# A change to a kernel

A Trainium2 kernel in raw Bass. Each change is traced through the code before it is run; then its result is given, and at the end why.

## The inputs

From the reference program:

~~~python
kernel_name = 'mk_pixart_seq_d4_seqx_r4_d05e4d'
~~~

The reference program's inputs, by name, type and shape:

~~~text
x: float32 [2, 1024, 256]
ctx_1024: float32 [2, 64, 256]
cond_1024: float32 [2, 256]
L0_xcond_Wq: float32 [256, 256]
L0_xcond_bq: float32 [256]
L0_xcond_Wkv: float32 [256, 512]
L0_xcond_bkv: float32 [512]
L0_xcond_Wp: float32 [256, 256]
L0_xcond_bp: float32 [256]
L0_xcond_Wss_q: float32 [256, 512]
L0_xcond_bss_q: float32 [512]
L0_xcond_Wss_kv: float32 [256, 512]
L0_xcond_bss_kv: float32 [512]
L1_xcond_ln_gamma: float32 [256]
L1_xcond_ln_beta: float32 [256]
L1_xcond_Wq: float32 [256, 256]
L1_xcond_Wk: float32 [256, 256]
L1_xcond_Wv: float32 [256, 256]
L1_xcond_router_W: float32 [768, 3]
L1_xcond_router_b: float32 [3]
L1_xcond_e_w1: float32 [3, 768, 512]
L1_xcond_e_b1: float32 [3, 512]
L1_xcond_e_w2: float32 [3, 512, 256]
L1_xcond_e_b2: float32 [3, 256]
L1_xcond_gate_w1: float32 [768, 256]
L1_xcond_gate_b1: float32 [256]
L1_xcond_gate_w2: float32 [256, 256]
L1_xcond_gate_b2: float32 [256]
L1_xcond_out_w: float32 [256, 256]
L1_xcond_out_b: float32 [256]
L2_xcond_W_mod: float32 [256, 1536]
L2_xcond_b_mod: float32 [1536]
L2_xcond_W_qkv: float32 [256, 768]
L2_xcond_b_qkv: float32 [768]
L2_xcond_W_proj: float32 [256, 256]
L2_xcond_b_proj: float32 [256]
L2_xcond_W_qc: float32 [256, 256]
L2_xcond_b_qc: float32 [256]
L2_xcond_W_kvc: float32 [256, 512]
L2_xcond_b_kvc: float32 [512]
L2_xcond_W_cproj: float32 [256, 256]
L2_xcond_b_cproj: float32 [256]
L2_xcond_W_mlp1: float32 [256, 1024]
L2_xcond_b_mlp1: float32 [1024]
L2_xcond_W_mlp2: float32 [1024, 256]
L2_xcond_b_mlp2: float32 [256]
L3_xcond_w_ada: float32 [256, 2304]
L3_xcond_b_ada: float32 [2304]
L3_xcond_w_qkv: float32 [256, 768]
L3_xcond_b_qkv: float32 [768]
L3_xcond_w_so: float32 [256, 256]
L3_xcond_b_so: float32 [256]
L3_xcond_w_q: float32 [256, 256]
L3_xcond_b_q: float32 [256]
L3_xcond_w_kv: float32 [256, 512]
L3_xcond_b_kv: float32 [512]
L3_xcond_w_co: float32 [256, 256]
L3_xcond_b_co: float32 [256]
L3_xcond_w_m1: float32 [256, 2048]
L3_xcond_b_m1: float32 [2048]
L3_xcond_w_m2: float32 [1024, 256]
L3_xcond_b_m2: float32 [256]
~~~

## The kernel

This version passes the check below. Parts that the changes do not touch are left out, as marked.

~~~python
from contextlib import ExitStack
import numpy as np
import concourse.bass as bass
import concourse.mybir as mybir
F32 = mybir.dt.float32
F32R = mybir.dt.float32r
ALU = mybir.AluOpType
ACT = mybir.ActivationFunctionType
X = mybir.AxisListType.X
P = 128
D = 256
KC = D // P
B = 2
L = 1024
T = L // P
NB = 2
TB = T // NB
# ... lines 18 to 21 left out
S = 64
# ... lines 23 to 65 left out
YT_ORDER = {1: 0, 4: 1, 7: 2}
N_ROW = 8
R_G_A, R_G_SA, R_G_CA, R_BP0, R_B_A, R_BCP, R_B_SA, R_B_CA = range(N_ROW)
def turns_before(m):
    return sum(2 * T * p + T * half + 9 < m for p in range(NP) for half in range(2))
TAIL = UNITS - LEAD
TAIL_KEY = 2 * TAIL + turns_before(UNITS)
def key_entries(p, half):
    return 2 * max(0, 2 * T * p + T * half + 10 - LEAD) + 2 * p + half + 1
def key_bank(n):
    k = n - TAIL_KEY
    spare = [4 + (TAIL_KEY + i + 2) % 3 for i in range(3)] + [1, 3]
    return 4 + (n + 2) % 3 if k < 0 else spare[k % 5]
def bursts_of(n):
    u = n % (2 * T)
    if n < 4 or u == 4:
        return ()
    return {5: (n - 5,), 6: (n - 5,), 7: (n - 5, n - 4)}.get(u, (n - 4,))
def bursts_at_end(n):
    first = (NP - 1) * T
    return {2 * first + 2: (first - 1,), 2 * first + 4: (), 2 * first + 6: (first, first + 1)}.get(n, (n // 2 - 2,))
def build(nc, out, g):
    es = ExitStack()
    with es:
        base = (nc.sbuf_base + 63) // 64 * 64
        top = [base]
        def at(name, shape, dt, offset):
            return nc.alloc_sbuf_tensor_at(name, shape, dt, offset=offset)
        def keep(name, shape, dt=F32):
            size = int(np.prod(shape[1:])) * 4
            o = top[0]
            top[0] = o + (size + 31) // 32 * 32
            return at(name, shape, dt, o)
        def region(size):
            o = top[0]
            top[0] += size
            return o
        def sem(name):
            return es.enter_context(nc.semaphore(name))
        ident = keep("ident", [P, P])
        head_mask = keep("head_mask", [P, HC])
        ones_ctx = keep("ones_ctx", [P, 32])
        ones_win = keep("ones_win", [P, 2, 32])
        ones_pair = keep("ones_pair", [P, 2 * HD])
        parity = keep("parity", [P, 2])
# ... lines 111 to 116 stand in the diff
        vb3 = keep("vb3", [P, D])
        rb = keep("rb", [P, E])
        colT = keep("colT", [P, N_COL])
        mod2 = keep("mod2", [P, B, N_MC])
        kT2 = keep("kT2", [P, 3, KC, B, S])
        v_ctx2 = keep("v_ctx2", [P, B, 3, HC, 32])
        kw2 = keep("kw2", [P, B, KC, S + E])
        N_VW = E * RH + D + E
        vw2 = keep("vw2", [P, B, N_VW])
        rc2 = keep("rc2", [P, B, E])
        x = keep("x", [P, 3 * TB, D])
        s_silu = at("s_silu", [P, KC, 32], F32, top[0])
        s_cond = at("s_cond", [P, KC, 32], F32, top[0] + 256)
        hTlo = at("hTlo", [P, NB, KC, BLK], F32R, top[0])
        hT = keep("hT", [P, NB, KC, BLK])
        s_st = at("s_st", [P, 16], F32, top[0])
        st = keep("st", [P, NB, TB, 6])
        mv = keep("mv", [P, NB, TB, 2])
        ve = keep("ve", [P, NB, TB])
        rstd = keep("rstd", [P, NB, TB])
        mx = keep("mx", [P, 2, H])
        mm = keep("mm", [P, 2, 2, T])
        mhl = keep("mhl", [P, 2, 2, 2, 2, T // 2], F32R)
        mmq = keep("mmq", [P, 2, 2, T // 2])
        mxT = keep("mxT", [2 * T, 2, P], F32R)
        filler = keep("filler", [P, BLK], F32R)
        row_of = keep("row_of", [P, B * N_ROW], F32R)
        row_hl = keep("row_hl", [P, D], F32R)
        fr = keep("fr", [P, 2, TB, 4])
        r1m = keep("r1m", [P, NB, TB])
        rm = keep("rm", [P, NB, TB])
        RA = region(40 * 1024 + 64)
        RC1 = region(34 * 1024)
        RC2 = region(24 * 1024)
        RF = region(48 * 1024)
        assert top[0] <= nc.sbuf_usable_end, (top[0], nc.sbuf_usable_end)
        K1 = 1024
        def weights(start, items):
            made, o = [], start
            for name, shape in items:
                made.append(at(name, shape, F32, o))
                o += (int(np.prod(shape[1:])) * 4 + 31) // 32 * 32
            return made, o
        (wq0, wp0, w1, w2, wv2, wg1, wg2, wout, wqk2), e0 = weights(RA, [
            ("wq0", [P, KC, D]), ("wp0", [P, KC, D]), ("w1", [P, E, KC, RH]),
# ... lines 162 to 281 left out
        ring_ready, ring_read, hi_ready, lo_ready, full_done, full_ready = (sem(n) for n in (
            "ring_ready", "ring_read", "hi_ready", "lo_ready", "full_done", "full_ready"))
        st_ready, st_read, pv2_done, acc_read, mt_ready = (sem(n) for n in (
            "st_ready", "st_read", "pv2_done", "acc_read", "mt_ready"))
# ... lines 286 to 331 left out
        def _(sp):
            sp.dma_start(s_ctx[:, :], g["ctx_1024"].rearrange("b s d -> (b s) d")).then_inc(ctx_ld, 16)
            sp.dma_start(ident[:, :], g["c_ident"]).then_inc(ident_ld, 16)
# ... lines 335 to 396 left out
        def _(pe):
# ... lines 398 to 406 left out
            for v in range(3):
                for c in range(KC):
                    ins = pe.transpose(ps[:, 1 + v, c * P:(c + 1) * P], s_xh[:, v, c * P:(c + 1) * P], ident[:, :])
            ins.then_inc(set_pe, 1)
            pe.wait_ge(s_q_ld, 16)
            for i in range(KC):
                for j in range(KC):
                    ins = pe.transpose(ps[:, 6, (j * KC + i) * P:(j * KC + i + 1) * P], s_q1[:, i, j * P:(j + 1) * P], ident[:, :])
# ... lines 415 to 418 left out
            pe.transpose(ps[:, 0, 0:N_COL], s_rows[0:N_COL, :], ident[0:N_COL, 0:N_COL]).then_inc(set_pe, 1)
# ... lines 420 to 454 left out
            def as_columns(bank, r, w512):
                for q in range(4):
                    n = 32 * sum(w.shape[2] > P * q for w in w512)
                    ins = pe.transpose(ps[:, bank, q * P:q * P + n], s_mrow[r][0:n, q * P:(q + 1) * P], ident[0:n, 0:n])
# ... lines 459 to 502 left out
            for c in range(KC):
                ins = pe.transpose(ps[0:64, 0, c * P:(c + 1) * P], s_cols[:, c, :], ident[:, :])
            ins.then_inc(set_pe, 1)
            pe.wait_ge(set_dve, 8)
            for b in range(B):
# ... lines 508 to 511 left out
                def ln(i, k, bank=None, b=b):
                    bank = 4 * k if bank is None else bank
                    for t in range(TB):
                        pe.wait_ge(xhat_ready, b * 2 * N_LN * TB + (2 * i + k) * TB + t + 1)
                        for c in range(KC):
                            ins = pe.transpose(ps[:, bank + c, t * P:(t + 1) * P], xhat[:, TB * k + t, c * P:(c + 1) * P], ident[:, :])
# ... lines 518 to 522 left out
                def residual(i, k, bank=None, whole=False):
                    bank = 4 * k if bank is None else bank
                    for c in range(KC):
                        if not whole or c == 0:
                            pe.wait_ge(yT_ready, b * 12 + 2 * (2 * YT_ORDER[i] + k) + (KC if whole else c + 1))
                        for t in range(TB):
                            turned = yT7[:, c, :] if (i, k) == (7, 1) else yT[:, k, c, :]
                            ins = pe.transpose(ps[:, bank + t // 2, t % 2 * D + c * P:t % 2 * D + (c + 1) * P],
                                               turned[:, t * P:(t + 1) * P], ident[:, :])
                            if c == KC - 1 and t % 2:
                                ins.then_inc(y_turned, 1)
# ... lines 534 to 547 left out
                def context_attention(i, norm, col, wq, step, w):
# ... lines 549 to 559 left out
                    def turn_maxima(k):
                        pe.wait_ge(cm_read, t0 + 2 * (k + 1))
                        for t in range(TB):
                            ins = pe.transpose(ps[:, 6 * k, t * P:(t + 1) * P], mxw[:, TB * k + t, :], ident[:, :])
# ... lines 564 to 661 left out
                def turn_evidence(k):
                    pe.wait_ge(p1_ready, b * NB + k + 1)
                    pe.sem_inc(passed, 1)
                    for t in range(TB):
                        ins = pe.transpose(ps[:, 2 + 3 * k, t * P:(t + 1) * P], p1[:, k, t, :, :].rearrange("p a s -> p (a s)"), ident[:, :])
# ... lines 667 to 684 left out
                def turn_logits(k):
# ... lines 686 to 689 left out
                    for t in range(TB):
                        ins = pe.transpose(ps[:, 3, t * P:(t + 1) * P], lg[:, t, :], ident[:, :])
# ... lines 692 to 757 left out
                for n in range(2, 2 * MC + 2):
# ... lines 759 to 794 left out
                    elif n == 17:
                        residual(1, 0, bank=2, whole=True)
                    elif n == 20:
                        ln(2, 0, bank=2)
                def values(k, tiles=range(TB), steps=range(KC)):
                    pe.wait_ge(hT_ready, b * 2 * N_HT + 2 * (4 + k + 1))
                    for t in tiles:
                        for c in steps:
                            ins = pe.matmul(ps[:, 2 + 2 * k + t // 2, t % 2 * D:(t % 2 + 1) * D], hT[:, k, c, t * P:(t + 1) * P],
                                            wv2[:, c, :], start=c == 0, stop=c == KC - 1)
                    if tiles[-1] == TB - 1 and steps[-1] == KC - 1:
# ... lines 806 to 809 left out
                residual(1, 1)
# ... lines 811 to 855 left out
                def turn_maxima(p, half):
                    bank = take_key()
                    pe.wait_ge(mt_ready, b * 2 * NP + 2 * p + half + 1)
                    pe.transpose(ps[0:2 * T, bank, 0:P], mhl[:, p % 2, half, :, :, :].rearrange("p e i t -> p (e i t)").bitcast(F32), ident[:, :]).then_inc(st_ready, 1)
# ... lines 860 to 881 left out
                def finish(p):
                    bank = take()
                    pe.wait_ge(acc_read, b * NP + p + 1)
                    for j in range(TB):
                        ins = pe.transpose(ps[:, bank, j * P:(j + 1) * P], accS[:, p % 2, j * P:(j + 1) * P], ident[:, :])
# ... lines 887 to 895 left out
                for n in range(-LEAD, TAIL):
                    (p, u), m = divmod(n, 2 * T), n + LEAD
                    q, at_m = divmod(m, 2 * T)
                    if n >= 0:
                        if n == 0:
                            pe.wait_ge(gates_ready, b + 1)
                        elif n == 1:
                            pe.wait_ge(full_ready, b * 4 + 4)
                        elif n == 6 * T:
                            pe.wait_ge(fill_ld, b * N_FILL + N_FILL)
                        if u % T == 0:
                            pe.wait_ge(mrow_ld[u // T], (b * NP + p + 1) * N_MROW)
                        key_scores(p, u, 0)
                    if m == 0:
                        pe.wait_ge(first_ld, b * N_FIRST + N_FIRST)
                    elif m == TB:
                        pe.wait_ge(fill_ld, b * N_FILL + N_SPR // 2)
                    elif m == T:
                        pe.wait_ge(spread_ld[0], b * (first + 2 * N_SPR) + first)
                    elif m == 9:
                        pe.wait_ge(full_ready, b * 4 + 2)
                        turn_maxima(0, 0)
                    elif at_m == 0:
                        pe.wait_ge(spread_ld[q % 3], loads[q])
                    query_scores(q, at_m)
                    left, right = slice(0, 2 * P), slice(2 * P, BLK)
                    if m < 6:
                        values(1, (1 + m // 2,), (m % 2,))
                    elif m == 6:
                        pe.wait_ge(full_ready, b * 4 + 1)
                        full_step(4, left)
                    elif m == 7:
                        full_step(4, right)
                        full_step(5, left)
                    elif m == 8:
                        full_step(5, right)
                    elif m == 9:
                        pe.wait_ge(st_read, b * N_KEY + 1)
                        full_step(6, left)
                    elif m == 10:
                        full_step(6, right)
                    elif m == 11:
                        full_step(7, left)
                        pe.wait_ge(v_ready, b * 3 + 2)
                        for j in range(3):
                            o = N_ROW * b + R_G_A + j
                            ins = pe.matmul(ps[:, 4 + j // 2, j % 2 * D:(j % 2 + 1) * D], row_of[:, o:o + 1].broadcast_to([P, P]), row_hl[:, :], start=True, stop=True)
# ... lines 943 to 953 stand in the diff
                    if at_m == 9 and 1 <= q < NP:
                        turn_maxima(q, 0)
                    elif at_m == 1 and 1 <= q <= NP:
                        turn_maxima(q - 1, 1)
                    if u == 13 and p >= 1:
                        finish(p - 1)
                for n in range(TAIL, UNITS, 2):
                    p, u = divmod(n, 2 * T)
                    if u % T == 0:
                        pe.wait_ge(mrow_ld[u // T], (b * NP + p + 1) * N_MROW)
                    for i in range(2):
                        for j in range(2):
                            key_scores(p, u + j, i)
                    for w in bursts_at_end(n):
                        for i in range(2):
                            weigh_values(w, i)
                    if n == TAIL:
                        turn_maxima(NP - 1, 1)
                    if u == 12:
                        finish(p - 1)
                for w in (UNITS // 2 - 2, UNITS // 2 - 1):
                    for i in range(2):
                        weigh_values(w, i)
                finish(NP - 1)
                assert uses == [N_RING] and keys == [N_KEY]
                for k in range(NB):
                    pe.wait_ge(ring_read, b * N_RING + N_RING)
                    for c in range(KC):
                        for t in range(TB):
                            ins = pe.transpose(ps[:, 4 * k + c, t * P:(t + 1) * P], xhat[:, TB * k + t, c * P:(c + 1) * P], ident[:, :])
                        ins.then_inc(ot_turned, 1)
                pe.wait_ge(rc1_ld, b * 9 * 16 + 9 * 16)
                pe.wait_ge(gates_in, b * 3 + 3)
                h0 = b * 2 * N_HT + 12
                projection(R_B_A, 0, wproj, hT, 2, (None, (hT_ready, h0 + 1), (hT_ready, h0 + 2)))
                projection(R_B_A, 1, wproj, hT, 6, (None, (hT_ready, h0 + 3), (hT_ready, h0 + 4)))
                context_attention(1, 3, 8, wqc, 3, wcp)
                TERMS = ((0, 0), (1, 0), (0, 1))
                n0 = b * 2 * NC_HID
                def hidden_features(k, m, terms=TERMS):
                    for wp, sp in terms:
                        for c in range(KC):
                            if m == 0 and sp == 1:
                                pe.wait_ge(hs_lo, b * NB * KC + k * KC + c + 1)
                            if m == 0 and (wp, sp) == (0, 0):
# ... lines 999 to 1015 left out
                for k in range(NB):
                    for m in range(NC_HID + 2):
# ... lines 1018 to 1027 left out
                        if k == 1 and m == 4:
                            residual(4, 0, bank=4, whole=True)
# ... lines 1030 to 1060 left out
                def window_turn_maxima(k):
                    pe.wait_ge(wt_read, u0 + TB * KC * (k + 1))
                    for t in range(TB):
                        ins = pe.transpose(ps[:, 2 - 2 * k, t * P:(t + 1) * P], mxw[:, TB * k + t, :], ident[:, :])
# ... lines 1065 to 1111 left out
                residual(4, 1)
# ... lines 1113 to 1152 left out
                def top_turn(t):
# ... lines 1154 to 1156 left out
                    for half in range(2):
                        if half and t:
                            pe.wait_ge(to_ready, t0 + t)
                        for j in range(4):
                            ins = pe.transpose(ps[:, 2 + half, j * P:(j + 1) * P], prob3[:, (t + 2) % 3, (4 * half + j) * P:(4 * half + j + 1) * P], ident[:, :])
# ... lines 1162 to 1167 left out
                def top_turn_outputs(t):
                    pe.wait_ge(to_ready, t0 + t + 1)
                    for c in range(KC):
                        ins = pe.transpose(ps[:, 2, c * P:(c + 1) * P], o_tok[:, t % 2, c * P:(c + 1) * P], ident[:, :])
# ... lines 1172 to 1264 left out
                for n in range(NC_HID, 2 * NC_HID + 2):
# ... lines 1266 to 1269 left out
                    if n == NC_HID + 2:
                        residual(7, 0, bank=2)
# ... lines 1272 to 1283 left out
                if b + 1 < B:
                    pe.wait_ge(qT_ready, (b + 1) * 2 * N_Q + 1)
                    residual(7, 1, bank=2)
                else:
                    residual(7, 1, bank=4)
        @block.scalar
        def _(act):
# ... lines 1291 to 1334 left out
            for b in range(B):
# ... lines 1336 to 1341 left out
                            return act.activation(dst, ps[:, bank + c, :], ACT.Copy)
                        table, scale, bias = cols
                        return affine(dst, ps[:, bank + c, :], table[:, scale + c:scale + c + 1], table[:, bias + c:bias + c + 1])
                    def high(c):
                        return hs1[:, k, c, :] if i == 1 else hs[:, k, 0, c, :] if i == 4 else hs3[k][:, c, :]
                    if i in (4, 7):
                        for c in range(KC):
                            evict(high(c), c).then_inc(hs2_hi if i == 4 else hs3_hi, 1)
                    for c in range(KC):
                        evict(hT[:, k, c, :], c).then_inc(hT_ready, 1)
                    if i == 1:
                        for c in range(KC):
                            ins = evict(high(c), c)
                        ins.then_inc(hs1_hi, 1)
                def query(i, k, col, bank=None, b=b):
                    bank = 4 * k + 2 if bank is None else bank
                    for c in range(KC):
                        act.wait_ge(q_done, b * 4 * N_Q + 2 * (2 * i + k) + c + 1)
                        ins = affine(qT[:, k, c, :], ps[:, bank + c, :], 1.0, colT[:, col + c:col + c + 1])
                    ins.then_inc(qT_ready, 1)
                def residual(k, bank, scale, bias, dst=yT):
                    for c in range(KC):
                        affine(dst[:, c, :] if dst is yT7 else dst[:, k, c, :], ps[:, bank + c, :], mod[:, scale + c:scale + c + 1],
                               bias[:, c:c + 1]).then_inc(yT_ready, 1)
                def context_attention(i, norm, norm_cols, col, next_ln, cols):
                    h0, u0 = b * 2 * NB + NB * i, b * 2 * N_CU + N_CU * i
                    def maxima(k):
                        act.wait_ge(cm_turned, h0 + k + 1)
                        act.activation(maxT[:, k, :], ps[:, 6 * k, :], ACT.Copy).then_inc(maxT_ready, 1)
                    def exp(u):
                        act.wait_ge(cs_ready, u0 + u + 1)
                        if u >= 2:
                            act.wait_ge(cpv_done, u0 + u - 1)
                        for r in range(0, 4, 2):
                            act.activation(ctxT[:, u % 2, r:r + 2, :], ps[:, r:r + 2, :], ACT.Exp, scale=QK_SCALE).then_inc(cs_exp, 1)
                    if i == 0 and b > 0:
                        query(i, 1, col, 6)
                    else:
                        ln(norm, 0, norm_cols)
                        query(i, 0, col)
                        ln(norm, 1, norm_cols)
                        query(i, 1, col)
                    maxima(0)
                    exp(0)
                    exp(1)
# ... lines 1387 to 1392 stand in the diff
                    act.wait_ge(p1_sub, b * NB + k + 1)
                    act.activation(p1[:, k, :, 0, :], p1[:, k, :, 0, :], ACT.Exp, scale=L1_SCALE).then_inc(p1_exp, 1)
                def evidence_turned(k):
                    act.wait_ge(p1_turned, b * NB + k + 1)
                    act.activation(p1T[:, k, :], ps[:, 2 + 3 * k, :], ACT.Copy).then_inc(p1T_hi, 1)
                def logits_exp(k):
                    act.wait_ge(lg_sub, b * NB + k + 1)
                    act.activation(lg[:, :, 0:E], lg[:, :, 0:E], ACT.Exp).then_inc(lg_exp, 1)
                def gate_hidden(k):
                    act.wait_ge(g1_done, b * NB + k + 1)
                    for m in range(KC):
                        ins = act.activation(g1[k][:, m, :], ps[:, 6 - 4 * k + m, :], ACT.Silu, bias=mod[:, M_HB + MC + m:M_HB + MC + m + 1])
                    ins.then_inc(g1_ready, 1)
                def gate(k):
                    act.wait_ge(g2_done, b * NB + k + 1)
                    for m in range(KC):
                        ins = act.activation(gT[:, k, m, :], ps[:, 2 + m, :], ACT.Sigmoid, bias=colT[:, C_GB2 + m:C_GB2 + m + 1])
                    ins.then_inc(gT_ready, 1)
                n0 = b * NB * MC
                evidence_exp(0)
                evidence_turned(0)
                gate_hidden(0)
                for n in range(NB * MC):
                    m = n % MC
                    act.wait_ge(h1_done, n0 + n + 1)
                    if n >= 4:
                        act.wait_ge(w2_done, n0 + n - 3)
                    for dst in (rhi[n % 4][:, :], ring[:, n % 4, :]):
                        ins = act.activation(dst, ps[:, n % 2, :], ACT.Silu, bias=mod[:, M_HB + m:M_HB + m + 1])
                    ins.then_inc(h1_act, 1)
                    if n == 1:
                        ln(1, 1, (colT, C_GAMMA, C_BETA))
                    elif n == 2:
                        logits_exp(0)
                        evidence_exp(1)
                    elif n == 4:
                        evidence_turned(1)
                    elif n == 5:
                        logits_exp(1)
                    elif n == 8:
                        gate_hidden(1)
                    elif n == 11:
                        gate(0)
                    elif n == 13:
                        gate(1)
                    elif n == 20:
                        ln(2, 0, (mod, M_SC_A, M_SH_A), 2)
                u0 = b * N_RING
                keys, turned = [0], {}
                def high_part(qk, k, bank):
                    col = (C_BQ2, C_BK2)[qk]
                    affine(dense[2 * qk][:, k * BLK:(k + 1) * BLK], ps[:, bank, :], 1.0, colT[:, col:col + 1]).then_inc(hi_ready, 1)
                for qk in range(2):
                    act.wait_ge(full_done, b * 6 + qk + 1)
                    high_part(qk, 0, 2 * qk)
                ln(2, 1, (mod, M_SC_A, M_SH_A))
                def next_key():
                    n = keys[0]
                    keys[0] += 1
                    act.wait_ge(st_ready, b * N_KEY + n + 1)
                    return key_bank(n)
                def maximum_rows(half):
                    act.activation(mxT[:, half, :], ps[0:2 * T, next_key(), 0:P], ACT.Copy).then_inc(st_read, 1)
                def probabilities(n, i):
                    bank = next_key()
                    if n % 2 == 0 and i == 0 and n >= 8:
                        act.wait_ge(pv2_done, b * T * NP + n // 2 - 3)
                    act.activation(pt[:, n % 8, i * 512:(i + 1) * 512], ps[:, bank, :], ACT.Exp, scale=QK_SCALE).then_inc(st_read, 1)
                def outputs(p):
                    act.wait_ge(pv2_done, b * T * NP + T * p + T)
                    if p >= 2:
                        act.wait_ge(ring_ready, u0 + turned[p - 2])
                    act.activation(accS[:, p % 2, :], ps[:, 7, :], ACT.Copy).then_inc(acc_read, 1)
                def full_part(qk, k, bank):
                    col = (C_BQ2, C_BK2)[qk] + 1
                    affine(full[qk][:, k, :], ps[:, bank, :], 1.0, colT[:, col:col + 1]).then_inc(full_ready, 1)
                act.wait_ge(ring_ready, u0 + 1)
                high_part(1, 1, 1)
                act.wait_ge(ring_ready, u0 + 2)
                high_part(0, 1, 3)
                act.wait_ge(full_done, b * 6 + 4)
                full_part(0, 0, 7)
                full_part(1, 0, 6)
                act.wait_ge(v_done, b * NB + NB)
                act.wait_ge(v2_clear, b + 1)
                for j in range(2):
# ... lines 1479 to 1484 stand in the diff
                act.activation(gates[:, 2, :], ps[:, 5, 0:D], ACT.Copy).then_inc(gates_ready, 1)
                act.wait_ge(full_done, b * 6 + 6)
                full_part(0, 1, 7)
                full_part(1, 1, 6)
                scored = 2
                for n in range(-LEAD, UNITS):
                    (p, u), m = divmod(n, 2 * T), n + LEAD
                    q, at_m = divmod(m, 2 * T)
                    if m < UNITS:
                        scored += 1
                    if 0 <= n < TAIL:
                        probabilities(n, 0)
                        probabilities(n, 1)
                    elif n >= TAIL and n % 2:
                        for i in range(2):
                            for unit in (n - 1, n):
                                probabilities(unit, i)
                    if at_m == 9 and 1 <= q < NP:
                        maximum_rows(0)
                    elif at_m == 1 and 1 <= q <= NP:
                        maximum_rows(1)
                    if u == 3 and p >= 1:
                        outputs(p - 1)
                    if u == 13 and p >= 1:
                        scored += 1
                        turned[p - 1] = scored
                outputs(NP - 1)
                for k in range(NB):
                    for c in range(KC):
                        act.wait_ge(ot_turned, b * NB * KC + k * KC + c + 1)
                        act.activation(hT[:, k, c, :], ps[:, 4 * k + c, :], ACT.Copy).then_inc(hT_ready, 1)
                context_attention(1, 3, None, C_BQC, 4, (mod, M_SC_M, M_SH_M))
                n0 = b * NB * NC_HID
                def mlp_out(done, k, scale, bias):
                    act.wait_ge(done, n0 + k * NC_HID + NC_HID)
                    residual(k, 4 + 2 * k, scale, bias)
                for n in range(NB * NC_HID):
                    act.wait_ge(h2_done, n0 + n + 1)
                    if n >= 4:
                        act.wait_ge(w22_done, n0 + n - 3)
                    m = n % NC_HID
                    for dst in (gelus[0], gelu):
                        ins = act.activation(dst[:, n % 4, :], ps[:, n % 4, :], ACT.Gelu_apprx_tanh, bias=colT[:, C_BM1 + m:C_BM1 + m + 1])
                    ins.then_inc(h2_ready, 1)
                    if n == 5:
                        ln(4, 1, (mod, M_SC_M, M_SH_M), 6)
                    if n == NC_HID + 1:
                        mlp_out(w22_done, 0, M_G_M, mod[:, M_BG + 2:M_BG + 2 + KC])
                    if n == NC_HID + 7:
                        ln(5, 0, (mod, M3_SC_SA, M3_SH_SA), 4)
                mlp_out(w22_done, 1, M_G_M, mod[:, M_BG + 2:M_BG + 2 + KC])
                def window_queries_keys(k):
                    for m in range(KC):
                        act.wait_ge(qk3_done, b * NB * 4 + 4 * k + m + 1)
                        affine(qT[:, k, m, :], ps[:, 4 * k + m, :], 1.0, colT[:, C_BQ3 + m:C_BQ3 + m + 1])
                    for m in range(KC):
                        act.wait_ge(qk3_done, b * NB * 4 + 4 * k + KC + m + 1)
                        for odd in range(2):
                            ins = affine(kp3[:, k, odd, m, :], ps[:, 4 * k + KC + m, :], parity[:, odd:odd + 1], bk3[:, odd, m:m + 1])
                    ins.then_inc(qk3_ready, 1)
                window_queries_keys(0)
                ln(5, 1, (mod, M3_SC_SA, M3_SH_SA))
                u0 = b * N_UNIT
                def window_maxima(k):
                    act.wait_ge(wm_turned, b * NB + k + 1)
                    act.activation(maxW[:, k, :], ps[:, 2 - 2 * k, :], ACT.Copy).then_inc(maxW_ready, 1)
                def window_exp(u):
                    act.wait_ge(ws_ready, u0 + u + 1)
                    if u >= 2:
                        act.wait_ge(wpv_done, u0 + u - 1)
                    act.activation(wprobT[:, u % 2, :, :].rearrange("p (r o) q -> p r (o q)", o=2), ps[:, 4:8, 0:2 * P], ACT.Exp, scale=QK_SCALE).then_inc(wp_exp, 1)
                t0 = b * T
                def top_copy(t):
                    act.wait_ge(ts_ready, t0 + t + 1)
                    if t >= 3:
# ... lines 1560 to 1565 stand in the diff
                    if u == 7:
                        window_maxima(1)
                    elif u == 11:
                        ln(6, 0, (mod, M3_SC_CA, M3_SH_CA), 0)
                    elif u == 12:
                        query(2, 0, C_BQ3C, 0)
                    elif u == 13:
                        top_copy(0)
                def exp(t):
                    act.wait_ge(top_sub, t0 + t + 1)
                    act.activation(prob3[:, (t + 2) % 3, :], prob3[:, (t + 2) % 3, :], ACT.Exp, scale=QK_SCALE).then_inc(top_exp, 1)
                def turned(t):
                    for half in range(2):
                        act.wait_ge(tp_turned, 2 * t0 + 2 * t + half + 1)
                        if t >= 2:
                            act.wait_ge(tpv_done, t0 + t - 1)
                        act.activation(probT[:, t % 2, 4 * half:4 * half + 4, :], ps[:, 2 + half, :].rearrange("p (j q) -> p j q", q=P), ACT.Copy).then_inc(tpT_ready, 1)
                def outputs3(t):
                    act.wait_ge(to_turned, t0 + t + 1)
                    act.activation(oT[:, t // TB, :, t % TB * P:(t % TB + 1) * P], ps[:, 2, 0:D].rearrange("p (c q) -> p c q", c=KC), ACT.Copy).then_inc(toT_ready, 1)
                def hidden(n):
                    k, m = n // NC_HID, n % NC_HID
                    act.wait_ge(h3_done, 2 * n0 + 2 * n + 1)
                    if m >= 4:
                        act.wait_ge(w32_done, n0 + n - 3)
                    act.activation(gate3[k][:, m % 4, :], ps[:, 4, :], ACT.Silu, bias=colT[:, C_BM13 + m:C_BM13 + m + 1]).then_inc(h3_read, 1)
                    act.wait_ge(h3_done, 2 * n0 + 2 * n + 2)
                    col = C_BM13 + NC_HID + m
                    affine(up3[k][:, m % 4, :], ps[:, 5, :], 1.0, colT[:, col:col + 1]).then_inc(h3_read, 1)
                def product_hi(n):
                    k, m = n // NC_HID, n % NC_HID
                    if n < N_POOL3:
                        act.wait_ge(prod_pool, b * N_POOL3 + n + 1)
                    else:
                        act.wait_ge(prod_dve, b * N_DVE3 + n + 1 - N_POOL3)
                    act.activation(prod_hi[k][:, m % 4, :], gate3[k][:, m % 4, :], ACT.Copy).then_inc(h3_hi, 1)
                def mlp3_out(k):
                    act.wait_ge(w32_done, n0 + k * NC_HID + NC_HID)
                    residual(k, 6 * (1 - k), M3_G_ML, mod[:, M_BG + 8:M_BG + 8 + KC], yT7 if k else yT)
                top_copy(1)
                exp(0)
                top_copy(2)
                turned(0)
                ln(6, 1, (mod, M3_SC_CA, M3_SH_CA))
                exp(1)
                query(2, 1, C_BQ3C)
# ... lines 1612 to 1665 left out
        def _(dve):
            steps = [0]
            def link(ins):
                steps[0] += 1
                ins.then_inc(dve_step, 1)
                dve.wait_ge(dve_step, steps[0])
# ... lines 1672 to 1714 left out
            dve.tensor_copy(filler[:, :].rearrange("p (a q) -> p a q", q=P), ident[:, :].unsqueeze(1).broadcast_to([P, TB, P]))
            dve.tensor_tensor(row_of[:, :], ident[:, 0:B * N_ROW], ident[:, 32:32 + B * N_ROW], ALU.add).then_inc(set_dve, 1)
# ... lines 1717 to 1751 left out
            link(ins)
            for c in range(KC):
                for b in range(B):
                    for dup in range(2):
                        ins = dve.tensor_scalar(s_ctxT[:, 0, c, b, dup, :], ps[:, 1, c * P + b * S:c * P + (b + 1) * S],
                                                mod2[:, b, M_SC_KV + c:M_SC_KV + c + 1], mod2[:, b, M_SH_KV + c:M_SH_KV + c + 1], ALU.mult, ALU.add)
            ins.then_inc(set_dve, 1)
            for i, m in enumerate(GATED):
                o = M_BG + KC * i
                ins = dve.tensor_tensor(mod2[:, :, o:o + KC], mod2[:, :, m:m + KC],
                                        colT[:, o:o + KC].unsqueeze(1).broadcast_to([P, B, KC]), ALU.mult)
            link(ins)
            for dup in range(2):
                to = s_cols[:, :, 32 * dup:32 * dup + B * N_ROW].rearrange("p c (b j) -> p b j c", j=N_ROW)
                dve.tensor_copy(to[:, :, R_G_A, :], mod2[:, :, M_G_A:M_G_A + KC])
                dve.tensor_copy(to[:, :, R_G_SA, :], mod2[:, :, M3_G_SA:M3_G_SA + KC])
                dve.tensor_copy(to[:, :, R_G_CA, :], mod2[:, :, M3_G_CA:M3_G_CA + KC])
                dve.tensor_copy(to[:, :, R_BP0, :], colT[:, C_BP0:C_BP0 + KC].unsqueeze(1).broadcast_to([P, B, KC]))
                dve.tensor_copy(to[:, :, R_BCP, :], colT[:, C_BCP:C_BCP + KC].unsqueeze(1).broadcast_to([P, B, KC]))
                dve.tensor_copy(to[:, :, R_B_A, :], mod2[:, :, M_BG:M_BG + KC])
                dve.tensor_copy(to[:, :, R_B_SA, :], mod2[:, :, M_BG + 4:M_BG + 4 + KC])
                ins = dve.tensor_copy(to[:, :, R_B_CA, :], mod2[:, :, M_BG + 6:M_BG + 6 + KC])
            ins.then_inc(set_dve, 1)
            dve.wait_ge(x_ld[0][0], 16)
            statistics(0, 0, 0)
            normalise(0, 0, 0)
            dve.wait_ge(set_pe, 9)
            plus_biases(M_HB, 2, 0, E, RH // P)
            plus_biases(M_HB + MC, 2, E, 1, KC)
            for b in range(B):
                ins = dve.tensor_tensor(rc2[:, b, :], ps[:, 2, 480 + 4 * b:480 + 4 * b + E], rb[:, :], ALU.add)
            ins.then_inc(set_dve, 1)
            dve.wait_ge(set_pe, 14)
            for m in range(KC):
                ins = dve.tensor_scalar(kT2[:, 0, m, :, :], ps[:, 1, m * P:(m + 1) * P].rearrange("p (b s) -> p b s", b=B),
                                        colT[:, C_BK0 + m:C_BK0 + m + 1], None, ALU.add)
            link(ins)
            pair_keys(0, 0)
            dve.wait_ge(x_ld[0][1], 48)
            statistics(0, 0, 1)
            dve.wait_ge(set_pe, 15)
            context_values(0, 3).then_inc(set_dve, 1)
            dve.wait_ge(set_pe, 16)
            link(dve.tensor_copy(row_hl[0:64, :], ps[0:64, 0, 0:D]))
            dve.tensor_tensor(row_hl[32:64, :], ps[32:64, 0, 0:D], row_hl[32:64, :].bitcast(F32), ALU.subtract).then_inc(set_dve, 1)
            dve.wait_ge(set_dve, 14)
# ... lines 1798 to 1806 stand in the diff
                        ins = dve.tensor_tensor(two, two, ps[:, bank + j, :], ALU.add)
                    return ins
# ... lines 1809 to 1816 stand in the diff
                    for c in range(KC):
                        dve.tensor_tensor(kblk[:, c, :, :], kT[:, i, c, :].unsqueeze(1).broadcast_to([P, HC, S]),
                                                head_mask[:, :].unsqueeze(2).broadcast_to([P, HC, S]), ALU.mult)
                    dve.tensor_copy(vx[:, :, 0:2 * HD], v_ctx[:, i, :, :])
                    dve.tensor_copy(vx[:, :, 2 * HD:], ones_ctx[:, :].unsqueeze(1).broadcast_to([P, HC, 64 - 2 * HD])).then_inc(kblk_ready, 1)
                def outputs(t, bank, u0, done, turned, ready):
                    dve.wait_ge(done, u0 + t + 1)
                    o = ps[:, bank, :].rearrange("p (j c) -> p j c", j=HC)
                    r = rs[:, t % 2 * H:(t % 2 + 1) * H].rearrange("p (j a) -> p j a", a=2)
                    link(dve.reciprocal(r, o[:, :, 2 * HD:2 * HD + 2]))
                    if t >= 2:
                        dve.wait_ge(turned, u0 + t - 1)
                    dve.tensor_tensor(o_tok[:, t % 2, :].rearrange("p (j a d) -> p j a d", j=HC, a=2), o[:, :, 0:2 * HD].rearrange("p j (a d) -> p j a d", a=2),
                                      r.unsqueeze(3).broadcast_to([P, HC, 2, HD]), ALU.mult).then_inc(ready, 1)
                def context_attention(i, step):
                    t0, u0 = b * T + T // 2 * i, b * 2 * N_CU + N_CU * i
                    def maximum(j):
                        dve.wait_ge(cm_ready, t0 + j + 1)
                        for t in range(2 * j, 2 * j + 2):
                            bank, o = 4 * (j // 2), t % 2 * D
                            ins = dve.tensor_reduce(mxw[:, t, :].rearrange("p (r n) -> p r n", r=4)[:, :, 0:4],
                                                    ps[:, bank:bank + 4, o:o + D].rearrange("p r (h s) -> p r h s", s=S), X, ALU.max)
                        ins.then_inc(cm_read, 1)
                    def divide(u):
                        bank = (4, 6, 4, 0)[u]
                        dve.wait_ge(csum_done, u0 + u + 1)
                        link(dve.reciprocal(rs2[:, u % 2, :], ps[:, bank + 1, :]))
                        dve.wait_ge(cpv_done, u0 + u + 1)
                        dve.tensor_tensor(oT[:, u // KC, u % KC, :], ps[:, bank, :], rs2[:, u % 2, :], ALU.mult).then_inc(co_ready, 1)
                    for j in range(T // 2):
                        maximum(j)
                    for u in range(N_CU):
                        divide(u)
                    link(residual(step, 0, 2))
                    statistics(b, step + 1, 0)
                    normalise(b, step + 1, 0)
                context_attention(0, 0)
                def evidence(k):
                    return ps[:, 3 + k, 0:TB * (S + E)].rearrange("p (t n) -> p t n", n=S + E)
                def evidence_centre(k):
                    dve.wait_ge(p1s_done, b * NB + k + 1)
                    sc = evidence(k)[:, :, 0:S]
                    link(dve.tensor_reduce(r1m[:, k, :], sc, X, ALU.max))
                    dve.tensor_tensor(p1[:, k, :, 0, :], sc, r1m[:, k, :].unsqueeze(2).broadcast_to([P, TB, S]), ALU.subtract).then_inc(p1_sub, 1)
                def evidence_divide(k):
                    dve.wait_ge(p1_exp, b * NB + k + 1)
# ... lines 1863 to 1920 left out
                link(residual(0, 1))
# ... lines 1922 to 1935 left out
                for n in range(NB * MC):
# ... lines 1937 to 1968 left out
                    elif n == 17:
                        add_expert(3)
                        link(residual(1, 0, 2))
# ... lines 1972 to 1985 left out
                link(residual(1, 1))
# ... lines 1987 to 2045 left out
                for n in range(NB * NC_HID):
                    hidden_lo(n)
                    if n == 1:
                        link(residual(3, 1, 6))
# ... lines 2050 to 2054 left out
                    if n == NC_HID + 3:
                        link(residual(4, 0, 4))
# ... lines 2057 to 2059 left out
                link(residual(4, 1))
# ... lines 2061 to 2091 left out
                for u in range(N_UNIT - 2):
                    if u + 9 < N_UNIT:
                        window_maximum(u + 9)
                    if u == 9:
                        link(residual(5, 0, 0))
# ... lines 2097 to 2145 left out
                def add(k, bank):
                    link(residual(6, k, bank))
                    statistics(b, 7, k)
                for t in range(T):
# ... lines 2150 to 2169 left out
                    if t == 0:
                        link(residual(5, 1))
# ... lines 2172 to 2182 left out
                for n in range(NC_HID, 2 * NC_HID):
# ... lines 2184 to 2186 left out
                    if n == NC_HID + 2:
                        residual(7, 0, 2).then_inc(x_final, 1)
# ... lines 2189 to 2201 left out
                residual(7, 1, 2 if b + 1 < B else 4).then_inc(x_final, 1)
        @block.gpsimd
        def _(pool):
# ... lines 2205 to 2213 left out
            for b in range(B):
# ... lines 2215 to 2253 left out
                def maximum_rows(p, half):
                    pool.wait_ge(st_read, b * N_KEY + key_entries(p, half))
                    pool.sem_inc(passed, 1)
                    for e in range(2):
                        r = 64 * e + 3 * HD
                        pool.dma_start(qx[r:r + 2, p % 4, half * BLK:(half + 1) * BLK].rearrange("r (t c) -> r t c", c=P), mxT[T * e:T * (e + 1), half, :]).then_inc(mrow_ld[half], 16)
# ... lines 2260 to 2292 left out
                for p in range(NP):
# ... lines 2294 to 2299 left out
                    elif p == 1:
                        pool.wait_ge(full_ready, b * 4 + 4)
# ... lines 2302 to 2428 left out
~~~

## The check

Each version is built for the chip and then run in the instruction-level simulator with its race detector on. The run must end, and the outputs must be finite and agree with the reference within bounds. A version can fail by a data race, a semaphore race, a deadlock, NaN or inf, wrong values, a read of memory that it has not written, or a refusal by the build. The simulator fills memory that was never written with NaN and refuses most reads of bytes that still belong to an earlier tile.

## Change 1, to the kernel above

~~~diff
--- before.py
+++ after.py
@@ -111,6 +111,7 @@
         minus_max = keep("minus_max", [P, KC, P])
         mxw = keep("mxw", [P, T, P])
         bk3 = keep("bk3", [P, 2, KC])
+        spare = keep("spare", [P, 3 * B])
         minus_half = keep("minus_half", [P, TB])
         sel_r = keep("sel_r", [P, E, P], F32R)
         vb2 = keep("vb2", [P, D])
@@ -943,11 +944,11 @@
                         ins.then_inc(gates_spread, 1)
                     elif m == 12:
                         full_step(7, right)
-                    elif m == 13:
-                        pe.wait_ge(full_ready, b * 4 + 3)
                     if n >= 0:
                         key_scores(p, u, 1)
-                    if 13 <= m and n < 4:
+                    if n == 0:
+                        pe.wait_ge(full_ready, b * 4 + 3)
+                    if 0 <= n < 4:
                         keep_busy(7, 2)
                     for i in bursts_of(n):
                         weigh_values(i // 2, i % 2)
@@ -1387,6 +1388,8 @@
                     maxima(1)
                     exp(2)
                     exp(3)
+                    if i == 1:
+                        act.activation(spare[:, 3 * b + 1:3 * b + 2], ident[:, 0:1], ACT.Gelu_apprx_tanh)
                     ln(next_ln, 0, cols, 2 * i)
                 context_attention(0, 0, (mod, M_SC_Q, M_SH_Q), C_BQ0, 1, (colT, C_GAMMA, C_BETA))
                 def evidence_exp(k):
@@ -1479,6 +1482,7 @@
                     ins = act.activation(v2[:, TB + 2 * j:TB + 2 * j + 2, 0:H * VS].rearrange("p t (h d) -> p t h d", d=VS)[:, :, :, 0:HD],
                                          ps[:, 4 + j, :].rearrange("p (t h d) -> p t h d", t=2, d=HD), ACT.Copy)
                 ins.then_inc(v_ready, 1)
+                act.activation(spare[:, 3 * b:3 * b + 1], ident[:, 0:1], ACT.Exp)
                 maximum_rows(0)
                 act.wait_ge(gates_spread, b + 1)
                 act.activation(gates[:, 0:2, :], ps[:, 4, :].rearrange("p (j n) -> p j n", j=2), ACT.Copy)
@@ -1560,6 +1564,7 @@
                         act.wait_ge(tp_turned, 2 * t0 + 2 * t - 4)
                     act.activation(prob3[:, (t + 2) % 3, :], ps[:, 0:2, :].rearrange("p a n -> p (a n)"), ACT.Copy).then_inc(ts_read, 1)
                 window_queries_keys(1)
+                act.activation(spare[:, 3 * b + 2:3 * b + 3], ident[:, 0:1], ACT.Exp)
                 window_maxima(0)
                 for u in range(N_UNIT):
                     window_exp(u)
@@ -1798,9 +1803,9 @@
             normalise(0, 0, 1)
             for b in range(B):
                 v_ctx, kT, rc = v_ctx2[:, b, :, :, :], kT2[:, :, :, b, :], rc2[:, b, :]
-                def residual(i, k, bank=None):
+                def residual(i, k, bank=None, steps=range(TB // 2)):
                     bank = 4 * k if bank is None else bank
-                    for j in range(TB // 2):
+                    for j in steps:
                         dve.wait_ge(y_turned, b * 4 * N_RES + 2 * (2 * i + k) + j + 1)
                         o = TB * ((2 * b + k) % 3) + 2 * j
                         two = x[:, o:o + 2, :].rearrange("p t d -> p (t d)")
@@ -1809,8 +1814,9 @@
                 def residual_norm(i):
                     link(residual(i, 0, 2))
                     statistics(b, i + 1, 0)
-                    link(residual(i, 1, 6))
+                    residual(i, 1, 6, (0,))
                     normalise(b, i + 1, 0)
+                    link(residual(i, 1, 6, (1,)))
                     statistics(b, i + 1, 1)
                     normalise(b, i + 1, 1)
                 def build_keys(i):
~~~

### Trace

1. The hunks, in order.
 - Hunk 1: `spare = keep("spare", [P, 3 * B])`, 6 fp32 = 24 bytes, padded to 32, in SBUF. Everything kept after it moves up by 32 bytes.
 - Hunk 2 (PE): `pe.wait_ge(full_ready, b * 4 + 3)` moves from m == 13 to n == 0, after `key_scores(p, u, 1)`. `keep_busy(7, 2)` now runs for 0 <= n < 4 (bank 7).
 - Hunk 3 (ACT): a one-column Gelu of `ident` into column 3b+1, when i == 1.
 - Hunk 4 (ACT): a one-column Exp into column 3b, after `v_ready`.
 - Hunk 5 (ACT): a one-column Exp into column 3b+2, after `window_queries_keys(1)`.
 - Hunk 6 (DVE): `residual` gains `steps`, default `range(TB // 2)`.
 - Hunk 7 (DVE): `residual_norm` runs step 0 of residual k=1 (bank 6), then `normalise(b, i + 1, 0)`, then step 1 (bank 7) with the link.

2. Space and names. Do the 32 bytes break an offset? `base` is rounded to 64, every `keep` size to 32, and overlays such as `s_silu` and `hTlo` take `top[0]` at their own line, so they move with it. The fp32 starts stay multiples of 4. The total cannot be formed, since `N_COL`, `N_MC` and `RH` are in lines left out; growth is small. The list `spare` inside `key_bank` is local to another function, so that bank rule keeps its own list.

3. What does LEAD permit? PE at n == 1 waits `full_ready >= 4b+4`, and the ACT increment behind it needs `full_done >= 6b+6`, which needs the last full step, issued by PE at m == 12. So n == 1 must fall after m == 12, which gives LEAD >= 12 in code that passes. `TAIL` is even by the ACT pairing. The exact LEAD is left out; both 12 and 14 are traced.

4. Hunk 2, LEAD = 14. At m = 13, n = -1: formerly a wait and a busy burst on bank 7; now only `query_scores`. At m = 14, n = 0: `gates_ready`, key scores, then `full_ready >= 3`, then `keep_busy(7, 2)`. The key banks: entry 0 is `turn_maxima(0, 0)`, bank 4+2 = 6. Entries 1 and 2 are n = 0, banks 4+(3%3) = 4 and 4+(4%3) = 5. Entry 3 is n = 1, bank 6.
 Bank 7 is last read by `full_part(0, 1, 7)`, the third `full_ready` increment of the batch. No key score before the moved wait lands in bank 7. Banks 4 and 5 are guarded by `gates_ready`, and bank 6 at n = 1 by `full_ready >= 4`.

5. Hunk 2, LEAD = 12. At m = 12, n = 0: `full_step(7, right)` precedes the moved wait in the same trip. ACT reaches `full_part(0, 1, 7)` after `maximum_rows(0)` and the gate copies. Those need `st_ready` and `gates_spread`, issued at m = 9 and m = 11. Nothing there needs a later PE instruction, so no cycle forms. The new burst at n = 0 follows the wait.
 Middle trip n = 3: a burst in bank 7, no `weigh_values`, since `bursts_of(n)` is empty for n < 4. At n = 5 the tuple is (0,), the first real accumulation, after all bursts. Last trips are unchanged. Does a burst meet ACT reading bank 7 through `outputs`? That runs at u == 3 only with p >= 1. Batch 1 enters through its own full steps and `full_ready >= 7`. The body of `keep_busy` is left out.

6. Can another increment meet the moved wait? `full_ready` is raised in order by ACT's `full_part`, four times a batch, and the base `b * 4` is unchanged. The order is 1, 2, then 3 and 4. No.

7. Hunks 3 to 5, operands. Output is `[P, 1]` fp32 SBUF, input `ident[:, 0:1]` fp32 SBUF, with default bias as the existing `ACT.Exp` calls have. All of that is legal on ScalarE.
 Columns: b = 0 gives 1, 0, 2; b = 1 gives 4, 3, 5; six columns of six, no rewrite. The printed lines never read `spare`, so NaN or stale data cannot travel from it.

8. Is the read of `ident` ordered after its DMA? The first new read on ACT is Exp after `act.wait_ge(v_done, ...)` in batch 0. ACT has by then passed `cm_turned`, raised by PE transposes whose operand is `ident`, and DVE's copy of `ident` feeds the setup too. The load is behind ACT through those waits. `ident` is a kept buffer, and no printed line rewrites it.

9. Table switches. The Trainium skill's ScalarE page says the compiler back end puts a load before each activation that needs one, so Gelu between Exps changes only when tables load, not values. None of the new calls increments a semaphore; the counts of `cs_exp`, `v_ready` and `qk3_ready` stay.

10. Hunk 7, data. k = 1 uses `x` slots `TB * ((2 * b + 1) % 3)`: 4..7 for b = 0 and 0..3 for b = 1. k = 0 uses 0..3 and 8..11. So `normalise(..., 0)` touches no tile that steps 0 and 1 write.
 Was the removed link the thing that made `statistics(b, i + 1, 0)` visible to `normalise(b, i + 1, 0)`? The pair now has an unlinked add between it. Elsewhere they stand directly adjacent: `statistics(0, 0, 0)` then `normalise(0, 0, 0)` at setup, and `statistics(b, i + 1, 1)` then `normalise(b, i + 1, 1)` with the same parts. The pair therefore carries its own waits, though its body is left out.

11. Does `statistics(..., 1)` see step 0's write? The link on step 1's add waits for a later instruction on DVE's FIFO queue, and before the change the same single link covered both adds. `link` counts in Python, one increment and one wait per call, so the numbers remain consistent.
 The waits are `y_turned` +1 then +2, in increasing order as before.

12. Hunk 7, bank release. `xhat_ready` for k = 0 now fires before DVE has read bank 7. Which PE writes does it admit? With `residual(i, 1, 6, ...)` fed by `projection(R_B_A, 1, wproj, hT, 6, ...)`, the successor is `context_attention(1, 3, ...)`. Its ln for k = 0 writes banks 0 and 1, and ACT's `query` reads banks 2 and 3 for k = 0. Banks 2 and 3 were freed by `link(residual(i, 0, 2))`, before `normalise(..., 0)`.
 The ln for k = 1 writes 4 and 5 and waits for `xhat_ready` of k = 1, behind step 1. Query k = 1 uses 6 and 7 after that. ACT's order is ln 0, query 0, ln 1, query 1. PE's own lines 549 to 559 and 518 to 522 are left out, so a filler burst into bank 7 there cannot be excluded.

13. Is the early overwrite of `xhat` for k = 0 safe? Its last readers are the `ot_turned` transposes, which precede both projections in PE order. The `y_turned` waits of k = 0 stand behind them, and the skill's TensorE page says matmuls complete in program order. Could PE stall needing step 1 before issuing bank 7's projection? The projection waits printed are on `hT_ready`, raised by ACT, independent of DVE's normalise.

14. Weighing. No fault is found in the printed lines. The riskiest access is the DVE read of bank 7 in step 1, now after `xhat_ready` for k = 0. It is closed by the k = 1 `pe.wait_ge(xhat_ready, ...)` in `ln` ahead of query k = 1 in banks 6 and 7. The remaining doubt is unseen PE filler there and the unseen space total. The forecast is a pass.

Verdict before the run: it passes the check (chance of passing: 80 in 100).

### Result

The version passed the check. It also gave the right result on a Trainium2 chip.

## Why change 1 passed

A near version failed with a data race:

~~~text
RaceCondition: Single-core race (core 0)
WRITE(mxT_84) without proper synchronization with prior op WRITE(mxT_84) which is Activation instruction #146, but this WRITE is only synchronized with Activation instructions through #143.
Prior Instruction I-9856 : ACT Activation out=[dt.float32r@mxT_84_set:[[256, 1], [1, 1]]] in=[dt.float32@ident_49_set:[[128, 1], [1, 1]], 0, 1, 0] func=ActivationFunctionType.Exp 
Current Instruction I-9858 : ACT Activation wait:S[st_ready]>=1 out=[dt.float32r@mxT_84_set:[[256, 16], [1, 128]]] in=[dt.float32@ps_set+3072:[[4096, 16], [1, 128]], 0, 1, 0] func=ActivationFunctionType.Copy  update:S[st_read]++1
~~~

From that version to this one:

~~~diff
--- before.py
+++ after.py
@@ -112,4 +112,5 @@
         mxw = keep("mxw", [P, T, P])
         bk3 = keep("bk3", [P, 2, KC])
+        spare = keep("spare", [P, 3 * B])
         minus_half = keep("minus_half", [P, TB])
         sel_r = keep("sel_r", [P, E, P], F32R)
@@ -1389,5 +1390,5 @@
                     exp(3)
                     if i == 1:
-                        act.activation(mxT[0:1, 0, 0:1], ident[0:1, 0:1], ACT.Gelu_apprx_tanh)
+                        act.activation(spare[:, 3 * b + 1:3 * b + 2], ident[:, 0:1], ACT.Gelu_apprx_tanh)
                     ln(next_ln, 0, cols, 2 * i)
                 context_attention(0, 0, (mod, M_SC_Q, M_SH_Q), C_BQ0, 1, (colT, C_GAMMA, C_BETA))
@@ -1482,5 +1483,5 @@
                                          ps[:, 4 + j, :].rearrange("p (t h d) -> p t h d", t=2, d=HD), ACT.Copy)
                 ins.then_inc(v_ready, 1)
-                act.activation(mxT[0:1, 0, 0:1], ident[0:1, 0:1], ACT.Exp)
+                act.activation(spare[:, 3 * b:3 * b + 1], ident[:, 0:1], ACT.Exp)
                 maximum_rows(0)
                 act.wait_ge(gates_spread, b + 1)
@@ -1564,5 +1565,5 @@
                     act.activation(prob3[:, (t + 2) % 3, :], ps[:, 0:2, :].rearrange("p a n -> p (a n)"), ACT.Copy).then_inc(ts_read, 1)
                 window_queries_keys(1)
-                act.activation(mxT[0:1, 0, 0:1], ident[0:1, 0:1], ACT.Exp)
+                act.activation(spare[:, 3 * b + 2:3 * b + 3], ident[:, 0:1], ACT.Exp)
                 window_maxima(0)
                 for u in range(N_UNIT):
~~~

The place most easily broken is the Exp placed between `v_ready` and `maximum_rows(0)`. Here its output is `spare[:, 3 * b:3 * b + 1]`. `spare = keep("spare", [P, 3 * B])` gives it bytes of its own, and each of the three new calls per batch gets a separate column. No printed line reads them or writes them a second time, so the result needs no ordering.

In the near version the same Exp wrote `mxT[0:1, 0, 0:1]`. The next ACT instruction is the Copy in `maximum_rows(0)`, which writes `mxT[:, half, :]` with half 0 and covers that element. The message names exactly this pair: Exp I-9856 as Activation #146, then Copy I-9858 with `wait:S[st_ready]>=1`. That wait comes from PE's transpose and orders the Copy only behind ACT instructions through #143, so nothing orders it after #146.

The deciding rule comes from the message: two overlapping ACT writes need an order between them (a wait or an explicit drain), and queue order does not count. The Trainium skill's TensorE and PSUM pages call the ACT queue strict FIFO and state no rule for two overlapping ACT writes to SBUF. Whether the near version would go wrong on a chip was not run. The passing version gave the right result on one.

The trace in hindsight. The forecast was right. Step 7 decided it: the new calls use columns 0 to 5 of `spare`, six of six, with "no rewrite", so no write needs an order against another. It did not name the overlap with `maximum_rows` that a shared target would cause. Recounted: key banks 6, 4, 5, 6 for entries 0 to 3; x slots 4..7 and 0..3 for k = 1. Steps 5, 10 and 12 rested on left-out bodies (`keep_busy`, `statistics` and `normalise`, the PE filler lines), step 4 on an unseen LEAD, step 2 on an unseen total. The pass settles for the check that space fits and no race was found there.

To carry over. When a dummy activation is added only for its function, check what else writes its output bytes, the next instruction on the same engine included: this checker wants a wait or an explicit drain even between two overlapping writes of ACT, so give the output bytes nobody else uses.
